# A change to a kernel

A Trainium2 kernel in raw Bass for eight cores. Each change is traced through the code before it is run; then its result is given, and at the end why.

## The inputs

From the reference program:

~~~python
kernel_name = 'mk_early_fusion_d2_tok_img768_r4_0912c6'
~~~

The reference program's inputs, by name, type and shape, before any split over the cores:

~~~text
x: float32 [32, 3, 64, 64]
txt: float32 [32, 77, 192]
L0_tok_W: float32 [192, 768]
L0_tok_b: float32 [192]
L0_attn_qkv_weight: float32 [576, 192]
L0_attn_qkv_bias: float32 [576]
L0_attn_proj_weight: float32 [192, 192]
L0_attn_proj_bias: float32 [192]
L0_ffn_gate_w: float32 [8, 192]
L0_ffn_shared_gate: float32 [2, 768, 192]
L0_ffn_shared_up: float32 [2, 768, 192]
L0_ffn_shared_down: float32 [2, 192, 768]
L0_ffn_routed_gate: float32 [8, 768, 192]
L0_ffn_routed_up: float32 [8, 768, 192]
L0_ffn_routed_down: float32 [8, 192, 768]
L1_attn_W_in: float32 [192, 1548]
L1_attn_conv_w: float32 [4, 1548]
L1_attn_theta_raw: float32 [1, 1, 12, 64, 1]
L1_attn_w_int_raw: float32 [1, 1, 6, 2, 64, 1]
L1_attn_decay_slopes: float32 [12]
L1_attn_score_scale: float32 [12]
L1_attn_score_bias: float32 [12]
L1_attn_phase_scale: float32 [12]
L1_attn_gated_norm_weight: float32 [1536]
L1_attn_W_readout: float32 [12, 128, 384]
L1_attn_W_gate: float32 [192, 1536]
L1_attn_W_out: float32 [2304, 192]
L1_ffn_ln1_g: float32 [192]
L1_ffn_ln1_b: float32 [192]
L1_ffn_qkv_w: float32 [576, 192]
L1_ffn_proj_w: float32 [192, 192]
L1_ffn_proj_b: float32 [192]
L1_ffn_ln2_g: float32 [192]
L1_ffn_ln2_b: float32 [192]
L1_ffn_gate_w: float32 [8, 192]
L1_ffn_gate_b: float32 [8]
L1_ffn_w1: float32 [8, 768, 192]
L1_ffn_b1: float32 [8, 768]
L1_ffn_w2: float32 [8, 192, 768]
L1_ffn_b2: float32 [8, 192]
~~~

## The kernel

This version passes the check below. Parts that the changes do not touch are left out, as marked.

~~~python
from contextlib import ExitStack, contextmanager
import numpy as np
import concourse.bass as bass
from concourse import mybir
F32 = mybir.dt.float32
BF16 = mybir.dt.bfloat16
I32 = mybir.dt.int32
ALU = mybir.AluOpType
ACT = mybir.ActivationFunctionType
X = mybir.AxisListType.X
NCORES = 8
BALL, NP_, NTXT, D = 32, 16, 77, 192
B = BALL // NCORES
L = NP_ + NTXT
T = B * L
TP = 124
TPG = 3
SPG = 4
GT = TP * TPG
G = T // GT
NTILE = T // TP
D1 = D - 128
KP = 768
HEADS, HD = 12, 16
HID, NE = 768, 8
IC = HID // 128
assert GT == SPG * L and G * GT == T and G == 1
class Core:
    def __init__(self, nc, ctx):
        self.nc = nc
        self.cleared = []
        self.stored = nc.alloc_semaphore("stored")
        self.H = self.sb(ctx, "H", [TP, NTILE * D])
        self.x0 = self.sb(ctx, "x0", [128, T])
        self.x1 = self.sb(ctx, "x1", [128, T])
        self.gmax = self.sb(ctx, "gmax", [128, 2])
        self.wmax = self.sb(ctx, "wmax", [128, 2])
        self.ident = self.sb(ctx, "ident", [128, 128])
        self.ones_row = self.sb(ctx, "ones_row", [1, 128])
        self.eps5 = self.sb(ctx, "eps5", [128, 1])
        self.eps6 = self.sb(ctx, "eps6", [128, 1])
        self.kbd = self.sb(ctx, "kbd", [128, HEADS // 4, SPG, 4, L])
        self.vo = self.sb(ctx, "vo", [L, SPG, HEADS, HD + 1])
        self.PS = ctx.enter_context(nc.psum_tensor("PS", [128, 8, 512], F32))
    def sb(self, ctx, name, shape, dt=F32):
        return ctx.enter_context(self.nc.sbuf_tensor(name, shape, dt))
    def keep_busy(self, pe, count):
        unit = self.ident[:, :].bitcast(BF16)
        for _ in range(count):
            pe.matmul(self.PS[:, 7, 0:256], unit[:, 0:128], unit[:, :], start=True, stop=True)
    def sem(self, ctx, name):
        self.sems.append(self.nc.alloc_semaphore(name))
        return self.sems[-1]
    @contextmanager
    def phase(self):
        self.sems = []
        with ExitStack() as ctx:
            yield ctx
        for sem in self.sems:
            self.nc.gpsimd.sem_clear(sem)
        self.nc.extend_free_semaphores([sem.num for sem in self.cleared])
        self.cleared = self.sems
# ... lines 63 to 65 left out
NST = NTT + NPT
# ... lines 67 to 72 left out
def embed(k, a, loads, mw, aw):
    nc = k.nc
    KC = KP // 128
    with k.phase() as ctx:
# ... lines 77 to 81 left out
        st = k.sb(ctx, "em_st", [128, NST + NTILE, 6])
        mv = k.sb(ctx, "em_mv", [128, NST + NTILE, 2])
        sd, rs, nb = (k.sb(ctx, "em_" + n, [128, NST + NTILE]) for n in ("sd", "rs", "nb"))
        xt = k.sb(ctx, "em_xt", [TP, NTILE, D])
# ... lines 86 to 93 left out
        stats = k.sem(ctx, "em_stats")
        aggr = [k.sem(ctx, f"em_aggr{g}") for g in range(4)]
# ... lines 96 to 101 left out
        turned = k.sem(ctx, "em_turned")
# ... lines 103 to 113 left out
        with nc.Block() as block:
            @block.sync
            def _(sp):
# ... lines 117 to 136 left out
            def _(po):
                po.memset(k.kbd[:, :, :, :, :], 0.0)
                for u in range(SPG):
                    po.memset(k.vo[:, u, :, HD:HD + 1], 1.0)
            @block.vector
            def _(v):
# ... lines 143 to 149 left out
                done = {"stats": 0, "halved": 0}
# ... lines 151 to 203 left out
            def _(pe):
# ... lines 205 to 229 left out
            def _(act):
                setup_scalar(act)
                def root(g):
                    lo, hi, p = groups[g]
                    act.wait_ge(aggr[g], hi - lo)
                    act.activation(sd[0:p, lo:hi], mv[0:p, lo:hi, 1], ACT.Sqrt, bias=k.eps5[0:p, :]).then_inc(sd_ready[g], 1)
                def sizes(g):
                    lo, hi, p = groups[g]
                    act.wait_ge(rs_ready[g], 1)
                    for x in range(lo, hi):
                        act.activation(size_of(g, slice(x - lo, x - lo + 1))[:, 0, :], tok[0:p, x, :], ACT.Abs,
                                       scale=rs[0:p, x:x + 1], bias=nb[0:p, x:x + 1]).then_inc(normed[g], 1)
# ... lines 242 to 246 left out
                for m in range(NPT):
                    act.wait_ge(mm, m + 1)
                    act.activation(tok[:, NTT + m, :], k.PS[:, m, 0:D], ACT.Copy).then_inc(ev, 1)
                sizes(TEXT1)
                root(IMAGE)
                root(OWN)
                sizes(IMAGE)
# ... lines 254 to 264 stand in the diff
        self.stats = k.sem(ctx, tag + "stats")
        self.aggr = k.sem(ctx, tag + "aggr")
        self.sd_ready = k.sem(ctx, tag + "sd_ready")
        self.rs_ready = k.sem(ctx, tag + "rs_ready")
# ... lines 269 to 289 stand in the diff
        for t in range(NTILE):
            dst = self.xt[:, t, :] if self.keep is None else self.keep[:, t * D:(t + 1) * D]
            v.tensor_scalar(dst, src[:, t * D:(t + 1) * D], mv[:, t * 2:t * 2 + 1],
                            self.rs[:, t:t + 1], ALU.subtract, ALU.mult).then_inc(self.xt_ready, 1)
    def tensor(self, pe):
        k = self.k
        for j in range(NTILE):
            pe.wait_ge(self.xt_ready, j + 1)
# ... lines 298 to 338 stand in the diff
    WQK = 2 * NC * 128
# ... lines 340 to 342 left out
    with k.phase() as ctx:
        w0, w1, p0, p1 = aw.w0, aw.w1, aw.p0, aw.p1
# ... lines 345 to 353 left out
        sm = k.sb(ctx, tag + "sm", [128, 16])
# ... lines 355 to 366 stand in the diff
            if count > 0:
                e.wait_ge(s[sem], count)
        def ready(e):
            e.wait_ge(aw.w_in, 16 * len(aw.loads))
# ... lines 371 to 378 left out
        with nc.Block() as block:
            @block.sync
            def _(sp):
                if inner:
                    inner.load(sp)
                if sync_work:
                    sync_work(sp)
            @block.gpsimd
            def _(po):
                po.memset(oT1[D1:128, :], 0.0).then_inc(s["rows_set"], 1)
                po.wait_ge(s["rows_set"], 1)
                po.memset(oT1[D1:D1 + 1, :], 1.0).then_inc(s["ones_set"], 1)
                po.wait_ge(s["ones_set"], 1)
                if pool_work:
                    if smooth:
                        po.wait_ge(s["smoothed"], 4)
                    pool_work(po)
            @block.vector
            def _(v):
# ... lines 398 to 403 stand in the diff
                        v.tensor_scalar(sm[0:n, 6 + c:7 + c], sm[0:n, 6 + c:7 + c], -0.65, None, ALU.mult).then_inc(s["smooth_sum"], 1)
                    v.wait_ge(s["smooth_sum"], 2)
                    for c, n in enumerate((128, D1)):
                        v.scalar_tensor_tensor(sm[0:n, 8 + c:9 + c], sm[0:n, 4 + c:5 + c], 0.35, sm[0:n, 6 + c:7 + c],
                                               ALU.mult, ALU.add).then_inc(s["smooth_sum"], 1)
# ... lines 409 to 423 left out
                def keep_k(c):
                    v.wait_ge(s["k_mm"], c + 1)
                    for j in (2, 3):
                        r = slice(32 * j, 32 * j + 32)
                        src = k.PS[r, KB[c], 0:GT].rearrange("p (s l) -> p s l", s=SPG)
# ... lines 429 to 458 left out
                normalise(SPG - 1)
# ... lines 460 to 472 stand in the diff
                        for q, src in ((0, k.gmax), (2, k.wmax)):
                            act.activation(sm[0:n, 4 + q + c:5 + q + c], src[0:n, c:c + 1], ACT.Ln).then_inc(s["smooth_ln"], 1)
                    act.wait_ge(s["smooth_sum"], 4)
                    for c, n in enumerate((128, D1)):
                        act.activation(sm[0:n, 10 + c:11 + c], sm[0:n, 8 + c:9 + c], ACT.Exp).then_inc(s["smooth_exp"], 1)
# ... lines 478 to 483 left out
                def keep_k(c):
                    act.wait_ge(s["k_mm"], c + 1)
                    for j in (0, 1):
                        r = slice(32 * j, 32 * j + 32)
                        src = k.PS[r, KB[c], 0:GT].rearrange("p (s l) -> p s l", s=SPG)
# ... lines 489 to 511 left out
                        turned_out(n // NC - 2)
# ... lines 513 to 522 stand in the diff
                ready(pe)
                def q_or_k(half, c):
                    wc = slice((half * NC + c) * 128, (half * NC + c + 1) * 128)
                    y = k.PS[:, (SB, KB)[half][c], 0:GT]
                    pe.matmul(y, w0[:, wc], k.x0[:, :], start=True, stop=False)
                    pe.matmul(y, w1[:, wc], k.x1[:, :], start=False, stop=True).then_inc(s[("q_mm", "k_mm")[half]], 1)
# ... lines 529 to 596 left out
class ExpertBuffers:
    def __init__(self, k, ctx, tag, up, down, n_up, gate, gate_b=None):
        self.up, self.down, self.n_up = up, down, n_up
        self.xh = k.sb(ctx, tag + "xh", [128, T], BF16)
        self.xl = k.sb(ctx, tag + "xl", [128, T], BF16)
        self.xr = k.sb(ctx, tag + "xr", [128, T], BF16)
        self.f0 = k.sb(ctx, tag + "f0", [128, SLOTS, n_up])
        self.f1 = k.sb(ctx, tag + "f1", [128, SLOTS, n_up])
        self.fd = k.sb(ctx, tag + "fd", [128, SLOTS, IC * D])
        self.ul, self.rl = (k.sb(ctx, tag + n, [128, SLOTS, n_up], BF16) for n in ("ul", "rl"))
        self.dl = k.sb(ctx, tag + "dl", [128, SLOTS, IC * D], BF16)
        self.w_in = [nc_sem(k, tag + f"w_in{h}") for h in range(SLOTS)]
        self.up_low = nc_sem(k, tag + "up_low")
        self.down_low = nc_sem(k, tag + "down_low")
        self.gate, self.gate_b = gate, gate_b
        self.g0 = k.sb(ctx, tag + "g0", [128, NE])
        self.g1 = k.sb(ctx, tag + "g1", [D1, NE])
        self.gbias = k.sb(ctx, tag + "gbias", [TP, NE])
        self.gate_in = nc_sem(k, tag + "gate_in")
        self.n_gate = 2 + (gate_b is not None)
# ... lines 617 to 622 left out
    def load(self, sp, e):
        h = e % SLOTS
        for dst, src in ((self.f0[:, h, :], self.up[e, 0:128, :]),
                         (self.f1[0:D1, h, :], self.up[e, 128:D, :]),
                         (self.f1[D1:2 * D1, h, :], self.up[e, 128:D, :]),
                         (self.fd[:, h, :].rearrange("p (c n) -> p c n", n=D),
                          self.down[e].rearrange("(c p) n -> p c n", p=128))):
            sp.dma_start(dst, src).then_inc(self.w_in[h], 16)
    def high(self, full, h, cols):
        return full[:, h, cols].bitcast(BF16)[:, 1::2]
    def low(self, po, e):
# ... lines 634 to 636 left out
        po.tensor_tensor(self.ul[:, h, :], self.f0[:, h, :], self.high(self.f0, h, every), ALU.subtract)
        po.tensor_tensor(self.rl[:, h, :], self.f1[:, h, :], self.high(self.f1, h, every), ALU.subtract).then_inc(self.up_low, 1)
        po.tensor_tensor(self.dl[:, h, :], self.fd[:, h, :], self.high(self.fd, h, slice(0, IC * D)), ALU.subtract).then_inc(self.down_low, 1)
# ... lines 640 to 647 stand in the diff
            k.sb(ctx, tag + n, [TP, NTILE, NE]) for n in ("lg", "pr", "key", "cand", "oh1", "oh2", "rank"))
# ... lines 649 to 654 left out
        self.x_high = k.sem(ctx, tag + "x_high")
        self.x_low = k.sem(ctx, tag + "x_low")
        self.done = 0
# ... lines 658 to 669 left out
    def load(self, sp):
        if self.b2 is not None:
            sp.dma_start(self.b2s[:, :, :], self.b2).then_inc(self.b2_in, 16)
    def logits(self, pe):
        k, eb = self.k, self.eb
# ... lines 675 to 691 left out
        pe.matmul(self.k.PS[0:TP, self.BANK, 0:D], self.cwT[:, :], self.b2s[:, t, :], start=True, stop=True).then_inc(self.b_mm, 1)
# ... lines 693 to 700 stand in the diff
        act.wait_ge(self.shifted, 1)
        act.activation(self.pr[:, :, :], self.pr[:, :, :], ACT.Exp).then_inc(self.exp_ready, 1)
    def turned_weights(self, act):
        act.wait_ge(self.cw_turned, 1)
        act.activation(self.cwT[:, :], self.k.PS[0:NTILE * NE, self.BANK, 0:TP], ACT.Copy).then_inc(self.cwT_ready, 1)
    def after(self, v, ins):
        self.done += 1
        ins.then_inc(self.step, 1)
        v.wait_ge(self.step, self.done)
    def shift(self, v):
        k, eb, lg = self.k, self.eb, self.lg
        for e in range(NE):
            ins = v.memset(self.rank[:, :, e], float(NE - e))
# ... lines 714 to 721 stand in the diff
            v.wait_ge(eb.gate_in, 16 * eb.n_gate)
            self.after(v, v.tensor_tensor(lg[:, :, :], lg[:, :, :], eb.gbias[:, :].unsqueeze(1).to_broadcast([TP, NTILE, NE]), ALU.add))
        self.after(v, v.tensor_reduce(self.r1[:, 0, :], lg[:, :, :], X, ALU.max))
        v.tensor_tensor(self.pr[:, :, :], lg[:, :, :], self.over(0), ALU.subtract).then_inc(self.shifted, 1)
# ... lines 726 to 731 left out
    def best(self, v, n):
        cand, oh = self.cand, (self.oh1, self.oh2)[n]
        src = self.pr if self.on_softmax else self.lg
        if n == 1:
            self.after(v, v.scalar_tensor_tensor(self.key[:, :, :], self.oh1[:, :, :], -1e30, src[:, :, :], ALU.mult, ALU.add))
            src = self.key
# ... lines 738 to 742 left out
    def weights(self, v):
# ... lines 744 to 751 left out
        if self.b2 is not None:
            v.sem_inc(self.cw_ready, 1)
    def add_biases(self, v, t):
# ... lines 755 to 761 stand in the diff
    LAG = 2
    NB = 3
    NCW = cw.shape[1] // NTILE
    GATE = (0, 1)
    UP = (2, 3) if gated else (0, 1, 2)
# ... lines 767 to 784 stand in the diff
        act_ready = k.sem(ctx, tag + "act_ready")
        hf_ready = k.sem(ctx, tag + "hf_ready")
        hi_ready = k.sem(ctx, tag + "hi_ready")
# ... lines 788 to 793 stand in the diff
        with nc.Block() as block:
            @block.sync
            def _(sp):
                norm.load(sp)
                router.load(sp)
                if b1 is not None:
                    sp.dma_start(b1s[:, :], b1).then_inc(b1_in, 16)
                for e in range(SLOTS, n_exp):
                    sp.wait_ge(down_mm, (e - SLOTS + 1) * IC)
# ... lines 803 to 808 stand in the diff
                    po.tensor_tensor(k.H[:, :], k.H[:, :], src[:, :], ALU.add).then_inc(added, 1)
                for e in range(SLOTS, n_exp):
                    eb.low(po, e)
                if pool_more:
                    pool_more(po)
            @block.tensor
            def _(pe):
                def first(e, c):
                    n = e * IC + c
                    h = e % SLOTS
                    if n == 0:
                        pe.wait_ge(router.x_high, 2)
                        pe.wait_ge(router.x_low, 2)
                    if c == 0:
                        pe.wait_ge(eb.w_in[h], 16 * eb.N_LOADS * (e // SLOTS + 1))
# ... lines 824 to 830 stand in the diff
                        y = k.PS[:, GATE[n % 2], 0:GT] if q < NQ - 1 else up_bank(n)
                        pe.matmul(y, uh, xh[:, :], start=True, stop=False)
                        pe.matmul(y, uh, xl[:, :], start=False, stop=False)
# ... lines 834 to 837 left out
                def second(e, c):
# ... lines 839 to 845 left out
                    for j in range(TPG):
                        if c == 0:
                            after(pe, y_added, (e - 2) * TPG + (2, 2, 3)[j])
                        y = down_tile(e, j)
                        t = slice(j * TP, (j + 1) * TP)
# ... lines 851 to 859 stand in the diff
                    first(e, c)
                    if b2 is not None and e == 1 and c < IC - 1:
# ... lines 862 to 867 left out
                for e, c in steps[-LAG:]:
# ... lines 869 to 877 stand in the diff
                act.preload_act_table(ACT.Silu if gated else ACT.Gelu)
                for e in range(n_exp):
                    for c in range(IC):
# ... lines 881 to 885 left out
                        else:
                            act.activation(up_bank(n), up_bank(n), ACT.Gelu,
                                           bias=b1s[:, e * IC + c:e * IC + c + 1]).then_inc(hf_ready, 1)
                        if b2 is not None and n == IC:
                            router.turned_weights(act)
# ... lines 891 to 900 stand in the diff
                        v.wait_ge(router.b_added, j + 1)
                    r = k.H[:, j * D:(j + 1) * D]
                    v.scalar_tensor_tensor(r, down_tile(e, j), cw[:, j * NCW + e:j * NCW + e + 1], r,
                                           ALU.mult, ALU.add).then_inc(y_added, 1)
                norm.vector(v)
                router.shift(v)
                for e in range(n_exp):
                    for c in range(IC):
# ... lines 909 to 923 left out
                        after(v, down_mm, n - NB + 1)
                        v.tensor_tensor(lo[:, c % NB, :], up_bank(n), hi[:, c % NB, :], ALU.subtract).then_inc(lo_ready, 1)
                        if e > 0 and 2 <= c < 2 + TPG:
# ... lines 927 to 932 stand in the diff
NZ = 1 + NKC + 2 * NQC
# ... lines 934 to 942 left out
class MixerWeights:
    def __init__(self, k, ctx, tag, a):
        sb = lambda n, shape: k.sb(ctx, tag + n, shape)
        self.wi0 = sb("wi0", [128, NWI * 128])
        self.wi1 = sb("wi1", [128, NWI * 128])
# ... lines 948 to 951 left out
        self.wo = sb("wo", [128, 3 * NKC, D])
# ... lines 953 to 971 left out
        for dst, src in self.small_loads:
            sp.dma_start(dst, src).then_inc(self.small_in, 16)
    def load_part(self, sp, part):
        for dst, src in (self.readout_loads, self.out_loads, self.in_loads, self.gate_loads)[part]:
            sp.dma_start(dst, src).then_inc(self.readout_in if part == 0 else self.w_in, 16)
    def scale(self, po):
# ... lines 978 to 987 left out
TH, WINT, PSC, TMP, PSA, STH, CBIAS, NSTH = range(8)
def mixer_setup(k, ctx, mw):
    par, hp, tw = mw.par, mw.hp, mw.tw
    s = {n: k.sem(ctx, "mm_" + n) for n in ("par_a", "par_v", "tw_a", "par_ready", "tw_ready")}
    def scalar(act):
        act.wait_ge(mw.small_in, 16 * len(mw.small_loads))
        act.activation(par[:, TH, :], par[:, TH, :], ACT.Sigmoid).then_inc(s["par_a"], 1)
        act.activation(par[:, PSA, :], par[:, PSC, :], ACT.Abs).then_inc(s["par_a"], 1)
        act.activation(par[:, STH, :], par[:, PSC, :], ACT.Sign).then_inc(s["par_a"], 1)
        act.activation(hp[:, 3:4], hp[:, 2:3], ACT.Abs).then_inc(s["tw_a"], 1)
        act.preload_act_table_set("natural_log_exp_and_others")
        act.activation(par[:, WINT, :], par[:, WINT, :], ACT.Exp).then_inc(s["par_a"], 1)
        act.wait_ge(s["tw_a"], 1)
        act.activation(hp[:, 4:5], hp[:, 3:4], ACT.Exp, scale=-1.0).then_inc(s["tw_a"], 1)
        act.wait_ge(s["tw_a"], 2)
        act.activation(hp[:, 5:6], hp[:, 4:5], ACT.Ln, bias=1.0).then_inc(s["par_a"], 1)
        act.wait_ge(s["tw_ready"], 1)
        act.activation(tw[:, :], tw[:, :], ACT.Exp, scale=hp[:, 7:8]).then_inc(s["tw_a"], 1)
        act.wait_ge(s["par_ready"], 2)
    def vector(v):
# ... lines 1008 to 1022 left out
        v.tensor_scalar(par[:, CBIAS, :], par[:, TH, :], -1.0, float(np.pi / 2), ALU.mult, ALU.add).then_inc(s["par_ready"], 1)
        v.wait_ge(s["par_v"], 6)
# ... lines 1025 to 1031 stand in the diff
    with k.phase() as ctx:
        wi0, wi1, wg0, wg1, wr, wo, cwt = mw.wi0, mw.wi1, mw.wg0, mw.wg1, mw.wr, mw.wo, mw.cwt
        par, hp, tw, ones, mean = mw.par, mw.hp, mw.tw, mw.ones, mw.mean
        sb = lambda n, *shape: k.sb(ctx, tag + n, [128, *shape])
# ... lines 1036 to 1041 left out
        yg = sb("yg", NKC, 2, GT)
# ... lines 1043 to 1045 left out
        sq = sb("sq", 2, 2, GT)
        z0, st, sa, pw, pd, iv = (sb(n, L) for n in ("z0", "st", "sa", "pw", "pd", "iv"))
# ... lines 1048 to 1060 stand in the diff
        CB = (0, 1, 6, 7, 0, 1, 6, 7, 0, 1, 6, 7, 6)
        CBPREV = tuple(max((j for j in range(i) if CB[j] == CB[i]), default=-1) for i in range(NZ))
# ... lines 1063 to 1065 left out
        WB, RT, RO, SS, RB, OB = 2, 3, (0, 4), 7, 2, (6, 3)
        out_tile = lambda j: k.PS[0:TP, OB[j // 2], (j % 2) * D:(j % 2 + 1) * D]
# ... lines 1068 to 1078 left out
        def after(e, sem, count):
            if count > 0:
                e.wait_ge(s[sem], count)
        def loaded(e):
            e.wait_ge(mw.w_in, 16 * len(mw.loads))
        with nc.Block() as block:
# ... lines 1085 to 1093 stand in the diff
                    after(pe, "z_taken", CBPREV[PLACE[m]] + 1)
                    if m == 0:
# ... lines 1096 to 1112 left out
                def spread(c, what):
# ... lines 1114 to 1147 left out
                def spread_scale():
                    pe.wait_ge(s["rs_ready"], 1)
                    for j in range(NTILE):
# ... lines 1151 to 1166 stand in the diff
                gate(0)
                conv(4)
# ... lines 1169 to 1192 left out
                for c in range(NKC):
# ... lines 1194 to 1202 left out
                    if c + 2 < NKC:
                        spread(c + 2, 1)
# ... lines 1205 to 1218 stand in the diff
                    act.activation(zdst(m), conv_out(m), ACT.Copy, scale=cwt[:, m, KS - 1:KS]).then_inc(s["tap_a"], 1)
# ... lines 1220 to 1243 left out
                def trig(c):
# ... lines 1245 to 1250 left out
                    act.activation(cs[:, c % 2, 1, :], r[:, c, :], ACT.Sin, scale=par[:, NSTH, c:c + 1],
                                   bias=par[:, STH, c:c + 1]).then_inc(s["trig_ready"], 1)
# ... lines 1253 to 1260 left out
                def keep(c, q):
# ... lines 1262 to 1325 left out
                for c in range(NKC):
# ... lines 1327 to 1343 left out
                    keep(c, 1)
                    if c == LAST:
                        tanh(0)
# ... lines 1347 to 1355 stand in the diff
                    n = 1 if m == 0 else SPG
# ... lines 1357 to 1421 left out
                def gated(c):
# ... lines 1423 to 1430 left out
                    v.tensor_tensor(yg[:, c, :, :], yg[:, c, :, :], rb.unsqueeze(1).to_broadcast([128, 2, GT]), ALU.mult).then_inc(s["gs_ready"], 1)
                    v.tensor_tensor(gr[:, c, :], gr[:, c, :], rb, ALU.mult).then_inc(s["gs_ready"], 1)
                def values(c):
                    v.wait_ge(s["th_ready"], 2 * c + 1)
                    v.scalar_tensor_tensor(yg[:, c, :, :], yg[:, c, :, :], 1.0, zz[:, c, :, :], ALU.add, ALU.mult).then_inc(s["y_ready"], 1)
                    v.wait_ge(s["th_ready"], 2 * c + 2)
                    v.scalar_tensor_tensor(gr[:, c, :], gr[:, c, :], 1.0, yr[:, c, :], ALU.add, ALU.mult).then_inc(s["y_ready"], 1)
# ... lines 1438 to 1454 left out
                v.tensor_reduce(ms[0:TP, :], k.PS[0:TP, SS, 400:400 + NKC * NTILE].rearrange("p (c j) -> p j c", j=NTILE),
                                X, ALU.add).then_inc(s["ms_ready"], 1)
                v.wait_ge(s["rt_ready"], 1)
                v.reciprocal(rs[0:TP, :], rt[0:TP, :]).then_inc(s["rs_ready"], 1)
                scaled(0)
                for c in range(NKC):
# ... lines 1461 to 1470 stand in the diff
                    po.wait_ge(s["az_ready"], c + 1)
                    po.tensor_scalar(dd[:, c, :], dd[:, c, :], par[:, TMP, c:c + 1], -1.0, ALU.mult, ALU.add).then_inc(s["d_ready"], 1)
                def refine(c):
                    po.wait_ge(s["r_ready"], c + 1)
                    po.tensor_tensor(dd[:, c, :], dd[:, c, :], r[:, c, :], ALU.mult).then_inc(s["e_ready"], 1)
                    po.wait_ge(s["e_ready"], 2 * c + 1)
                    po.tensor_scalar(dd[:, c, :], dd[:, c, :], 1.0, 2.0, ALU.mult, ALU.add).then_inc(s["e_ready"], 1)
                    po.wait_ge(s["e_ready"], 2 * c + 2)
                    po.tensor_tensor(r[:, c, :], dd[:, c, :], r[:, c, :], ALU.mult).then_inc(s["inv_ready"], 1)
                for c in range(NKC):
                    divisor(c)
                for c in range(EARLY):
                    refine(c)
                po.wait_ge(s["h_ready"], NKC)
                po.memset(k.kbd[:, :, :, :, :], 0.0)
def program(nc, a, out):
# ... lines 1487 to 1492 stand in the diff
            aw = AttentionWeights(k, part, "at1_", a["at1_w"], a["at1_proj"])
            def first_loads(sp):
                aw.load(sp)
            def expert_loads(sp):
                eb.load_gate(sp)
                for e in range(SLOTS):
                    eb.load(sp, e)
            def first_low(po):
# ... lines 1501 to 1534 stand in the diff
    def heads32(w):
# ... lines 1536 to 1628 left out
    for core in range(NCORES):
# ... lines 1630 to 1638 left out
~~~

## The check

Each version is built for the chip and then run in the instruction-level simulator with its race detector on. The run must end, and the outputs must be finite and agree with the reference within bounds. A version can fail by a data race, a semaphore race, a deadlock, NaN or inf, wrong values, a read of memory that it has not written, or a refusal by the build. The simulator fills memory that was never written with NaN and refuses most reads of bytes that still belong to an earlier tile.

## Change 1, to the kernel above

~~~diff
--- before.py
+++ after.py
@@ -254,11 +254,20 @@
                 act.wait_ge(x_turned, 1)
                 act.activation(k.x0[:, :], k.PS[:, 6, 0:GT], ACT.Copy)
                 act.activation(k.x1[0:D1, :], k.PS[0:D1, 7, 0:GT], ACT.Copy)
-class Norm:
-    def __init__(self, k, ctx, tag, src, xt, keep=None, gain=None):
-        self.k, self.src, self.xt, self.keep, self.gain = k, src, xt, keep, gain
+class Spread:
+    def __init__(self, k, ctx, tag):
         self.st = k.sb(ctx, tag + "st", [TP, NTILE * 6])
         self.mv = k.sb(ctx, tag + "mv", [TP, NTILE * 2])
+    def sums(self, v, src, t):
+        return v.bn_stats(self.st[:, t * 6:(t + 1) * 6], src[:, t * D:(t + 1) * D])
+    def aggregate(self, v, t):
+        return v.bn_aggr(self.mv[:, t * 2:t * 2 + 2], self.st[:, t * 6:t * 6 + 6])
+class Norm:
+    def __init__(self, k, ctx, tag, src, xt, keep=None, gain=None, spread=None):
+        self.k, self.src, self.xt, self.keep, self.gain = k, src, xt, keep, gain
+        self.known = spread is not None
+        self.spread = spread if self.known else Spread(k, ctx, tag)
+        self.st, self.mv = self.spread.st, self.spread.mv
         self.sd = k.sb(ctx, tag + "sd", [TP, NTILE])
         self.rs = k.sb(ctx, tag + "rs", [TP, NTILE])
         self.gb = k.sb(ctx, tag + "gb", [128, 4])
@@ -269,21 +278,23 @@
         self.xt_ready = k.sem(ctx, tag + "xt_ready")
         self.turned = k.sem(ctx, tag + "turned")
         self.gb_in = k.sem(ctx, tag + "gb_in")
-        self.x_ready = k.sem(ctx, tag + "x_ready")
+        self.x0_ready = k.sem(ctx, tag + "x0_ready")
+        self.x1_ready = k.sem(ctx, tag + "x1_ready")
     def load(self, sp):
         if self.gain:
             for n, ap in enumerate(self.gain):
                 sp.dma_start(self.gb[0:128, n:n + 1], ap[0:128, :]).then_inc(self.gb_in, 16)
                 sp.dma_start(self.gb[0:D1, n + 2:n + 3], ap[128:D, :]).then_inc(self.gb_in, 16)
     def vector(self, v, wait=None):
-        st, mv, src = self.st, self.mv, self.src
-        if wait is not None:
-            v.wait_ge(wait, NTILE)
-        for t in range(NTILE):
-            v.bn_stats(st[:, t * 6:(t + 1) * 6], src[:, t * D:(t + 1) * D]).then_inc(self.stats, 1)
-        v.wait_ge(self.stats, NTILE)
-        for t in range(NTILE):
-            v.bn_aggr(mv[:, t * 2:t * 2 + 2], st[:, t * 6:t * 6 + 6]).then_inc(self.aggr, 1)
+        mv, src = self.mv, self.src
+        if not self.known:
+            for t in range(NTILE):
+                if wait is not None:
+                    v.wait_ge(wait, t + 1)
+                self.spread.sums(v, src, t).then_inc(self.stats, 1)
+            for t in range(NTILE):
+                v.wait_ge(self.stats, t + 1)
+                self.spread.aggregate(v, t).then_inc(self.aggr, 1)
         v.wait_ge(self.sd_ready, 1)
         v.reciprocal(self.rs[:, :], self.sd[:, :]).then_inc(self.rs_ready, 1)
         v.wait_ge(self.rs_ready, 1)
@@ -298,41 +309,48 @@
             pe.transpose(k.PS[:, 0, j * TP:(j + 1) * TP], self.xt[:, j, 0:128], k.ident[0:TP, 0:TP])
             ins = pe.transpose(k.PS[0:D1, 1, j * TP:(j + 1) * TP], self.xt[:, j, 128:D], k.ident[0:TP, 0:TP])
         ins.then_inc(self.turned, 1)
-        k.keep_busy(pe, 8)
+        k.keep_busy(pe, 5)
         self.done(pe)
     def root(self, act):
-        act.wait_ge(self.aggr, NTILE)
+        if not self.known:
+            act.wait_ge(self.aggr, NTILE)
         act.activation(self.sd[:, :], self.mv[:, :].rearrange("p (t s) -> p t s", s=2)[:, :, 1], ACT.Sqrt,
                        bias=self.k.eps5[0:TP, :]).then_inc(self.sd_ready, 1)
-    def scalar(self, act):
+    def rows_a(self, act):
         k, gb = self.k, self.gb
-        self.root(act)
         if self.gain:
             act.wait_ge(self.gb_in, 64)
         act.wait_ge(self.turned, 1)
-        for c, (dst, n) in enumerate(((k.x0, 128), (k.x1, D1))):
-            if self.gain:
-                ins = act.activation(dst[0:n, :], k.PS[0:n, c, 0:GT], ACT.Identity,
-                                     scale=gb[0:n, 2 * c:2 * c + 1], bias=gb[0:n, 2 * c + 1:2 * c + 2])
-            else:
-                ins = act.activation(dst[0:n, :], k.PS[0:n, c, 0:GT], ACT.Copy)
-            ins.then_inc(self.x_ready, 1)
+        if self.gain:
+            act.activation(k.x0[:, :], k.PS[:, 0, 0:GT], ACT.Identity, scale=gb[:, 0:1], bias=gb[:, 1:2]).then_inc(self.x0_ready, 1)
+        else:
+            act.activation(k.x0[:, :], k.PS[:, 0, 0:GT], ACT.Copy).then_inc(self.x0_ready, 1)
+    def rows_b(self, v):
+        k, gb = self.k, self.gb
+        if self.gain:
+            v.wait_ge(self.gb_in, 64)
+        v.wait_ge(self.turned, 1)
+        if self.gain:
+            v.tensor_scalar(k.x1[0:D1, :], k.PS[0:D1, 1, 0:GT], gb[0:D1, 2:3], gb[0:D1, 3:4], ALU.mult, ALU.add).then_inc(self.x1_ready, 1)
+        else:
+            v.tensor_copy(k.x1[0:D1, :], k.PS[0:D1, 1, 0:GT]).then_inc(self.x1_ready, 1)
     def done(self, e):
-        e.wait_ge(self.x_ready, 2)
+        e.wait_ge(self.x0_ready, 1)
+        e.wait_ge(self.x1_ready, 1)
 class AttentionWeights:
-    def __init__(self, k, ctx, tag, w, proj):
+    def __init__(self, k, ctx, tag, w, proj, home=None):
         cols = w.shape[1]
-        self.w0 = k.sb(ctx, tag + "w0", [128, cols])
-        self.w1 = k.sb(ctx, tag + "w1", [128, cols])
-        self.p0 = k.sb(ctx, tag + "p0", [128, D])
-        self.p1 = k.sb(ctx, tag + "p1", [128, D])
+        if home is None:
+            home = [k.sb(ctx, tag + n, [128, cols + D]) for n in ("wp0", "wp1")]
+        self.w0, self.p0 = home[0][:, 0:cols], home[0][:, cols:cols + D]
+        self.w1, self.p1 = home[1][:, 0:cols], home[1][:, cols:cols + D]
         self.loads = [(self.w0[:, :], w[0:128, :]), (self.w1[:, :], w[128:256, :]), (self.p0[:, :], proj[0:128, :]),
                       (self.p1[:, :], proj[128:256, :])]
         self.w_in = nc_sem(k, tag + "w_in")
     def load(self, sp):
         for dst, src in self.loads:
             sp.dma_start(dst, src).then_inc(self.w_in, 16)
-def attention(k, tag, resid, aw, smooth=False, sync_work=None, pool_work=None, twice=None):
+def attention(k, tag, resid, aw, spread, smooth=False, sync_work=None, pool_work=None, twice=None):
     nc = k.nc
     NC = HEADS // 4
     NU = SPG * NC
@@ -355,12 +373,12 @@
         outer = inner = None
         if twice:
             rows = qT[0:TP, 0:2, :].rearrange("p a n -> p (a n)")[:, 0:NTILE * D].rearrange("p (t d) -> p t d", d=D)
-            outer = Norm(k, ctx, tag + "no_", k.H, None, keep=resid)
+            outer = Norm(k, ctx, tag + "no_", k.H, None, keep=resid, spread=spread)
             inner = Norm(k, ctx, tag + "ni_", resid, rows, gain=twice)
         names = ("smooth_ln", "smooth_sum", "smooth_exp", "smooth_cs", "smooth_inv", "smoothed",
                  "q_mm", "k_mm", "q_ev", "k_ev_a", "k_ev_v", "v_mm", "v_ev", "s_mm", "mx_ready",
                  "s_free", "p_ready", "p_turned", "pt_ready", "o_mm", "rz_ready", "o_ready", "o_turned", "ot_ready",
-                 "y_mm", "rows_set", "ones_set")
+                 "y_mm", "y_added", "stats", "rows_set", "ones_set")
         s = {n: k.sem(ctx, tag + n) for n in names}
         SB, KB, TB, TO, OB = (0, 1, 2), (3, 4, 5), (4, 5), 3, (6, 7)
         def after(e, sem, count):
@@ -398,6 +416,8 @@
                 if inner:
                     outer.vector(v)
                     inner.vector(v, wait=outer.xt_ready)
+                    inner.rows_b(v)
+                    inner.done(v)
                 if smooth:
                     v.wait_ge(s["smooth_ln"], 4)
                     for c, n in enumerate((128, D1)):
@@ -460,13 +480,17 @@
                 for j in range(TPG):
                     v.wait_ge(s["y_mm"], j + 1)
                     r = resid[:, j * D:(j + 1) * D]
-                    v.tensor_tensor(r, k.PS[0:TP, SB[j], 0:D], r, ALU.add)
+                    v.tensor_tensor(r, k.PS[0:TP, SB[j], 0:D], r, ALU.add).then_inc(s["y_added"], 1)
+                    v.wait_ge(s["y_added"], j + 1)
+                    spread.sums(v, resid, j).then_inc(s["stats"], 1)
+                    v.wait_ge(s["stats"], j + 1)
+                    spread.aggregate(v, j)
             @block.scalar
             def _(act):
                 if inner:
-                    act.preload_act_table(ACT.Sqrt)
                     outer.root(act)
-                    inner.scalar(act)
+                    inner.root(act)
+                    inner.rows_a(act)
                 if smooth:
                     act.preload_act_table_set("natural_log_exp_and_others")
                     for c, n in enumerate((128, D1)):
@@ -513,10 +537,11 @@
                 turned_p(NU - 1)
                 turned_out(SPG - 2)
                 turned_out(SPG - 1)
+                act.preload_act_table(ACT.Sqrt)
             @block.tensor
             def _(pe):
                 if inner:
-                    k.keep_busy(pe, 52)
+                    k.keep_busy(pe, 30)
                     inner.tensor(pe)
                 else:
                     k.keep_busy(pe, 36)
@@ -640,8 +665,8 @@
 def nc_sem(k, name):
     return k.nc.alloc_semaphore(name)
 class Router:
-    def __init__(self, k, ctx, tag, cw, on_softmax, eb, b2=None, n_cols=NE):
-        self.k, self.cw, self.on_softmax, self.eb, self.b2 = k, cw, on_softmax, eb, b2
+    def __init__(self, k, ctx, tag, cw, on_softmax, eb, norm, b2=None, n_cols=NE):
+        self.k, self.cw, self.on_softmax, self.eb, self.norm, self.b2 = k, cw, on_softmax, eb, norm, b2
         self.cwv = cw[:, :].rearrange("p (t e) -> p t e", e=n_cols)
         self.n_cols = n_cols
         self.lg, self.pr, self.key, self.cand, self.oh1, self.oh2, self.rank = (
@@ -693,8 +718,8 @@
     def scalar(self, act):
         k, eb = self.k, self.eb
         act.activation(eb.xh[:, :], k.x0[:, :], ACT.Copy).then_inc(self.x_high, 1)
+        act.wait_ge(self.norm.x1_ready, 1)
         act.activation(eb.xr[0:D1, :], k.x1[0:D1, :], ACT.Copy).then_inc(self.x_high, 1)
-        act.preload_act_table(ACT.Exp)
         act.wait_ge(self.l_mm, 1)
         act.activation(self.lg[:, :, :], k.PS[0:TP, self.BANK, 0:NTILE * NE].rearrange("p (t e) -> p t e", e=NE),
                        ACT.Copy).then_inc(self.l_ready, 1)
@@ -714,8 +739,11 @@
         self.after(v, ins)
         if self.n_cols > NE:
             self.after(v, v.memset(self.cwv[:, :, NE:self.n_cols], 0.5))
+        self.norm.rows_b(v)
+        v.wait_ge(self.x_high, 1)
+        v.tensor_tensor(eb.xl[:, :], k.x0[:, :], eb.xh[:, :], ALU.subtract).then_inc(self.x_low, 1)
+        self.norm.done(v)
         v.wait_ge(self.x_high, 2)
-        v.tensor_tensor(eb.xl[:, :], k.x0[:, :], eb.xh[:, :], ALU.subtract).then_inc(self.x_low, 1)
         v.tensor_tensor(eb.xr[D1:2 * D1, :], k.x1[0:D1, :], eb.xr[0:D1, :], ALU.subtract).then_inc(self.x_low, 1)
         v.wait_ge(self.l_ready, 1)
         if eb.gate_b is not None:
@@ -755,7 +783,7 @@
         v.wait_ge(self.b_mm, t + 1)
         r = self.k.H[:, t * D:(t + 1) * D]
         v.tensor_tensor(r, self.k.PS[0:TP, self.BANK, 0:D], r, ALU.add).then_inc(self.b_added, 1)
-def experts(k, tag, cw, n_exp, eb, gated, on_softmax, src, gain=None, add_in=False, b1=None, b2=None, sync_more=None,
+def experts(k, tag, cw, n_exp, eb, gated, on_softmax, src, spread, out=None, gain=None, add_in=False, b1=None, b2=None, sync_more=None,
             pool_more=None):
     nc = k.nc
     NQ = 2 if gated else 1
@@ -767,18 +795,18 @@
     DOWN = ((4, 5), (6, 7 if gated else 3))
     assert IC % NB == 0
     def up_bank(n):
-        return k.PS[:, UP[n % len(UP)], 0:GT]
+        return k.PS[:, 6 if gated and n == 2 else UP[n % len(UP)], 0:GT]
     def down_tile(e, j):
         return k.PS[0:TP, DOWN[e % 2][j // 2], (j % 2) * D:(j % 2 + 1) * D]
     with k.phase() as ctx:
         xh, xl, xr, f0, f1, fd, ul, rl, dl = eb.xh, eb.xl, eb.xr, eb.f0, eb.f1, eb.fd, eb.ul, eb.rl, eb.dl
-        router = Router(k, ctx, tag + "rt_", cw, on_softmax, eb, b2, NCW)
         b1s = k.sb(ctx, tag + "b1s", [128, n_exp * IC])
         sg = k.sb(ctx, tag + "sg", [128, 2, GT])
         hi = k.sb(ctx, tag + "hi", [128, NB, GT], BF16)
         lo = k.sb(ctx, tag + "lo", [128, NB, GT], BF16)
         norm = Norm(k, ctx, tag + "n_", src, sg[0:TP, :, :].rearrange("p a n -> p (a n)")[:, 0:NTILE * D].rearrange("p (t d) -> p t d", d=D),
-                    gain=gain)
+                    gain=gain, spread=spread)
+        router = Router(k, ctx, tag + "rt_", cw, on_softmax, eb, norm, b2, NCW)
         added = k.sem(ctx, tag + "added")
         b1_in = k.sem(ctx, tag + "b1_in")
         up_mm = k.sem(ctx, tag + "up_mm")
@@ -788,6 +816,8 @@
         lo_ready = k.sem(ctx, tag + "lo_ready")
         down_mm = k.sem(ctx, tag + "down_mm")
         y_added = k.sem(ctx, tag + "y_added")
+        tile_mm = k.sem(ctx, tag + "tile_mm")
+        stats = k.sem(ctx, tag + "stats")
         def after(e, sem, count):
             if count > 0:
                 e.wait_ge(sem, count)
@@ -803,6 +833,11 @@
                     eb.load(sp, e)
                     if sync_more and 4 <= e < 8:
                         sync_more(sp, e - 4)
+                if out is not None:
+                    for j in (0, 2):
+                        sp.wait_ge(y_added, (n_exp - 1) * TPG + j + 1)
+                        sp.dma_start(out[:, j, :], k.H[:, j * D:(j + 1) * D]).then_inc(k.stored, 16)
+                    sp.wait_ge(k.stored, 16 * TPG)
             @block.gpsimd
             def _(po):
                 if add_in:
@@ -824,7 +859,8 @@
                         pe.wait_ge(eb.up_low, e + 1)
                     if gated:
                         after(pe, act_ready, n - 1)
-                    after(pe, lo_ready, n - len(UP) + 1)
+                    if not (gated and n == 2):
+                        after(pe, lo_ready, n - len(UP) + 1)
                     for q in range(NQ):
                         w = slice(q * HID + c * 128, q * HID + (c + 1) * 128)
                         uh, rh = eb.high(f0, h, w), eb.high(f1, h, w)
@@ -851,9 +887,12 @@
                         pe.matmul(y, hi[:, c % NB, t], dh, start=(c == 0 and j != 1), stop=False)
                         pe.matmul(y, hi[:, c % NB, t], dl[:, h, w], start=False, stop=False)
                         ins = pe.matmul(y, lo[:, c % NB, t], dh, start=False, stop=(c == IC - 1 and j != 0))
-                    ins.then_inc(down_mm, 1)
+                        if n == n_exp * IC - 1:
+                            ins.then_inc(tile_mm, 1)
+                    if n < n_exp * IC - 1:
+                        ins.then_inc(down_mm, 1)
                 steps = [(e, c) for e in range(n_exp) for c in range(IC)]
-                k.keep_busy(pe, 28)
+                k.keep_busy(pe, 12)
                 norm.tensor(pe)
                 router.logits(pe)
                 for n, (e, c) in enumerate(steps):
@@ -869,9 +908,10 @@
                     second(e, c)
             @block.scalar
             def _(act):
-                act.preload_act_table(ACT.Sqrt)
-                norm.scalar(act)
-                norm.done(act)
+                norm.root(act)
+                act.preload_act_table(ACT.Exp)
+                norm.rows_a(act)
+                act.wait_ge(norm.x0_ready, 1)
                 router.scalar(act)
                 if b1 is not None:
                     act.wait_ge(b1_in, 16)
@@ -891,10 +931,18 @@
                         act.wait_ge(hf_ready, n + 1)
                         after(act, down_mm, n - NB + 1)
                         act.activation(hi[:, c % NB, :], up_bank(n), ACT.Copy).then_inc(hi_ready, 1)
+                if out is None:
+                    act.preload_act_table(ACT.Sqrt)
+                else:
+                    act.wait_ge(y_added, (n_exp - 1) * TPG + 2)
+                    act.dma_start(out[:, 1, :], k.H[:, D:2 * D]).then_inc(k.stored, 16)
             @block.vector
             def _(v):
                 def add(e, j):
-                    v.wait_ge(down_mm, (e + 1) * IC)
+                    if e < n_exp - 1:
+                        v.wait_ge(down_mm, (e + 1) * IC)
+                    else:
+                        v.wait_ge(tile_mm, j + 1)
                     if add_in and e == 0 and j == 0:
                         v.wait_ge(added, 1)
                     if b2 is not None and e == 1:
@@ -927,6 +975,15 @@
                             add(e - 1, c - 2)
                 for j in range(TPG):
                     add(n_exp - 1, j)
+                    if out is None and j > 0:
+                        v.wait_ge(y_added, (n_exp - 1) * TPG + j)
+                        spread.sums(v, k.H, j - 1).then_inc(stats, 1)
+                if out is None:
+                    v.wait_ge(y_added, n_exp * TPG)
+                    spread.sums(v, k.H, TPG - 1).then_inc(stats, 1)
+                    for j in range(TPG):
+                        v.wait_ge(stats, j + 1)
+                        spread.aggregate(v, j)
 KH, KQ, HH = 12, 6, 64
 NKC = KH // 2
 NQC = KQ // 2
@@ -1025,7 +1082,7 @@
         v.tensor_scalar(par[:, STH, :], par[:, NSTH, :], -1.0, None, ALU.mult).then_inc(s["par_ready"], 1)
         v.tensor_scalar(par[:, TMP, :], par[:, PSA, :], -1.0, None, ALU.mult)
     return scalar, vector
-def memory_mixer(k, tag, mw):
+def memory_mixer(k, tag, mw, spread, sync_work):
     nc = k.nc
     NWO = 3 * NKC
     LAST = NKC - 1
@@ -1048,13 +1105,14 @@
         wk = sb("wk", 2, L)
         ms, rt, rs = (sb(n, NTILE) for n in ("ms", "rt", "rs"))
         yr, gr = dd, r
-        norm = Norm(k, ctx, tag + "n_", k.H, yg[0:TP, 0, :, :].rearrange("p a n -> p (a n)")[:, 0:NTILE * D].rearrange("p (t d) -> p t d", d=D))
+        norm = Norm(k, ctx, tag + "n_", k.H, yg[0:TP, 0, :, :].rearrange("p a n -> p (a n)")[:, 0:NTILE * D].rearrange("p (t d) -> p t d", d=D),
+                    spread=spread)
         gt = k.kbd[:, :, :, :, :].rearrange("p c s j l -> p (c s j l)").rearrange("p (c i n) -> p c i n", c=NKC, i=2)
         names = ("sel_in", "z_mm", "tap_a", "tap_v", "z_taken", "z0_ready", "z_ready", "q_ready", "az_ready", "d_ready",
                  "sp_a", "sp_ready", "sp_v", "den_v", "wk_set", "wk_ready", "r_a", "r_ready", "e_ready", "inv_ready", "late_v",
                  "late_ready", "w_mm", "rt_mm", "trig_ready", "zw_ready", "aw_ready", "rot_ready", "run_v", "prod_ready", "f_ready",
                  "g_mm", "g_ready", "h_ready", "sq_ready", "ssq_mm", "ms_ready", "rt_ready", "rs_ready", "rsb_mm", "ro_mm", "kept",
-                 "gs_ready", "th_ready", "y_ready", "wo_mm")
+                 "gs_ready", "th_ready", "y_ready", "tile_mm", "h_added", "stats")
         s = {n: k.sem(ctx, tag + n) for n in names}
         ORDER = (1, 2, 3, 4, 5, 0, 6, 7, 8, 9, 10, 11, 12)
         PLACE = {m: i for i, m in enumerate(ORDER)}
@@ -1085,9 +1143,11 @@
             @block.sync
             def _(sp):
                 sp.dma_start(sel[:, :, :, :], mw.sel_dram).then_inc(s["sel_in"], 16)
+                sp.wait_ge(s["z_mm"], NZ)
+                sync_work(sp)
             @block.tensor
             def _(pe):
-                k.keep_busy(pe, 28)
+                k.keep_busy(pe, 10)
                 norm.tensor(pe)
                 loaded(pe)
                 def conv(m):
@@ -1151,16 +1211,14 @@
                         ins = pe.matmul(k.PS[:, RB, j * TP:(j + 1) * TP], rs[0:TP, j:j + 1].to_broadcast([TP, 128]),
                                         k.ident[0:TP, 0:TP], start=True, stop=True)
                     ins.then_inc(s["rsb_mm"], 1)
-                def out_product(c, q):
-                    if c == 0 and q == 0:
+                def out_product(n, j):
+                    c, q = divmod(n, 3)
+                    if n == 0 and j == 0:
                         pe.wait_ge(s["run_v"], 2 * NKC)
                     pe.wait_ge(s["y_ready"], 2 * c + (1, 1, 2)[q])
-                    n = 3 * c + q
-                    for j in range(TPG):
-                        t = slice(j * TP, (j + 1) * TP)
-                        y = yg[:, c, q, t] if q < 2 else gr[:, c, t]
-                        ins = pe.matmul(out_tile(j), y, wo[:, n, :], start=(n == 0 and j != 1), stop=(n == NWO - 1 and j != 0))
-                    ins.then_inc(s["wo_mm"], 1)
+                    t = slice(j * TP, (j + 1) * TP)
+                    y = yg[:, c, q, t] if q < 2 else gr[:, c, t]
+                    return pe.matmul(out_tile(j), y, wo[:, n, :], start=(n == 0 and j != 1), stop=(n == NWO - 1 and j != 0))
                 conv(1)
                 conv(2)
                 conv(3)
@@ -1205,14 +1263,18 @@
                     if c < LAST:
                         squares(c)
                 k.keep_busy(pe, 24)
-                for c in range(NKC):
-                    for q in range(3):
-                        out_product(c, q)
+                for n in range(NWO - 6):
+                    for j in range(TPG):
+                        out_product(n, j)
+                for j in range(TPG):
+                    for n in range(NWO - 6, NWO):
+                        ins = out_product(n, j)
+                    ins.then_inc(s["tile_mm"], 1)
             @block.scalar
             def _(act):
-                act.preload_act_table(ACT.Sqrt)
-                norm.scalar(act)
+                norm.root(act)
                 act.preload_act_table(ACT.Silu)
+                norm.rows_a(act)
                 loaded(act)
                 def tap(m):
                     act.wait_ge(s["z_mm"], PLACE[m] + 1)
@@ -1347,9 +1409,11 @@
                     keep(c, 2)
                 for c in range(1, NKC):
                     tanh(c)
+                act.preload_act_table(ACT.Sqrt)
             @block.vector
             def _(v):
                 norm.vector(v)
+                norm.rows_b(v)
                 loaded(v)
                 v.memset(wk[:, 1, 0:1], 0.0).then_inc(s["wk_set"], 1)
                 def taps(m):
@@ -1461,10 +1525,14 @@
                     if c + 1 < NKC:
                         scaled(c + 1)
                     values(c)
-                v.wait_ge(s["wo_mm"], NWO)
                 for j in range(TPG):
+                    v.wait_ge(s["tile_mm"], j + 1)
                     h = k.H[:, j * D:(j + 1) * D]
-                    v.scalar_tensor_tensor(h, out_tile(j), rs[0:TP, j:j + 1], h, ALU.mult, ALU.add)
+                    v.scalar_tensor_tensor(h, out_tile(j), rs[0:TP, j:j + 1], h, ALU.mult, ALU.add).then_inc(s["h_added"], 1)
+                    v.wait_ge(s["h_added"], j + 1)
+                    spread.sums(v, k.H, j).then_inc(s["stats"], 1)
+                    v.wait_ge(s["stats"], j + 1)
+                    spread.aggregate(v, j)
             @block.gpsimd
             def _(po):
                 def divisor(c):
@@ -1487,6 +1555,7 @@
     with ExitStack() as ctx:
         k = Core(nc, ctx)
         mw = MixerWeights(k, ctx, "mm_", a)
+        spread = Spread(k, ctx, "rows_")
         with ExitStack() as part:
             eb = ExpertBuffers(k, part, "ex1_", a["ex1_up"], a["ex1_down"], 2 * HID, a["rt1_gate"])
             cw = k.sb(part, "cw1", [TP, NTILE * (NE + 2)])
@@ -1501,34 +1570,24 @@
                 for e in range(SLOTS):
                     eb.low(po, e)
             embed(k, a, first_loads, mw, aw)
-            attention(k, "at1_", k.H, aw, smooth=True, sync_work=expert_loads, pool_work=first_low)
-            experts(k, "ex1_", cw, NE + 2, eb, True, True, k.H, sync_more=mw.load_part, pool_more=mw.scale)
-        memory_mixer(k, "mm_", mw)
+            attention(k, "at1_", k.H, aw, spread, smooth=True, sync_work=expert_loads, pool_work=first_low)
+            experts(k, "ex1_", cw, NE + 2, eb, True, True, k.H, spread, sync_more=mw.load_part, pool_more=mw.scale)
+        aw = AttentionWeights(k, None, "at2_", a["at2_w"], a["at2_proj"], home=(mw.wi0, mw.wi1))
+        memory_mixer(k, "mm_", mw, spread, aw.load)
         with ExitStack() as part:
             k.Zr = k.sb(part, "Zr", [TP, NTILE * D])
-            aw = AttentionWeights(k, part, "at2_", a["at2_w"], a["at2_proj"])
             eb = ExpertBuffers(k, part, "ex2_", a["ex2_up"], a["ex2_down"], HID, a["rt2_gate"], a["rt2_gate_b"])
             cw = k.sb(part, "cw2", [TP, NTILE * NE])
             def second_loads(sp):
-                aw.load(sp)
                 eb.load_gate(sp)
                 for e in range(SLOTS):
                     eb.load(sp, e)
             def second_low(po):
                 for e in range(SLOTS):
                     eb.low(po, e)
-            attention(k, "at2_", k.Zr, aw, sync_work=second_loads, pool_work=second_low, twice=(a["ln1_g"], a["ln1_b"]))
-            experts(k, "ex2_", cw, NE, eb, False, False, k.Zr, gain=(a["ln2_g"], a["ln2_b"]), add_in=True, b1=a["ex2_b1"], b2=a["ex2_b2"])
-        store(k, out)
-def store(k, out):
-    nc = k.nc
-    with k.phase() as ctx:
-        with nc.Block() as block:
-            @block.sync
-            def _(sp):
-                sp.dma_start(out.rearrange("b l d -> (b l) d").rearrange("(t p) d -> p t d", p=TP),
-                             k.H[:, :].rearrange("p (t d) -> p t d", d=D)).then_inc(k.stored, 16)
-                sp.wait_ge(k.stored, 16)
+            attention(k, "at2_", k.Zr, aw, spread, sync_work=second_loads, pool_work=second_low, twice=(a["ln1_g"], a["ln1_b"]))
+            experts(k, "ex2_", cw, NE, eb, False, False, k.Zr, spread,
+                    out=out.rearrange("b l d -> (b l) d").rearrange("(t p) d -> p t d", p=TP), gain=(a["ln2_g"], a["ln2_b"]), add_in=True, b1=a["ex2_b1"], b2=a["ex2_b2"])
 def layout(x):
     def col(v, n=1):
         return v.reshape(-1, n)
~~~

### Trace

1. The hunks, in order.
- `Spread` is split out of `Norm`: `st`, `mv`, `sums`, `aggregate`. `known` skips the statistics.
- `x_ready` becomes `x0_ready` and `x1_ready`. `scalar` becomes `rows_a` (ACT, bank 0) and `rows_b` (DVE, bank 1).
- `AttentionWeights` gets `home`: slices of two buffers.
- Attention: `y_added` and `stats` are added, with per-tile sums after the residual add. Table preloads move.
- Router: `x1_ready` wait on ACT, `rows_b` in `shift`, `xl` before `xr`.
- Experts: bank 6 for gated n == 2, no `lo_ready` wait there, `tile_mm` on the last step, sums or split stores at the end.
- Mixer: `sync_work` after `z_mm` NZ; the last six out products run tile by tile, with `tile_mm` for `wo_mm`.
- Program: one `Spread`, `at2_` weights in `mw.wi0` and `mw.wi1`, `store` removed.

2. Who writes `mv` before a known `Norm` reads it? Attention 1 ends with `spread.sums(v, resid, j)` after `wait_ge(s["y_added"], j + 1)`, then `aggregate` after `stats` j + 1, with resid = H. The experts of part 1 read H. They end with sums of H, which the mixer reads. The mixer's own sums of H serve `outer` in attention 2. That attention sums Zr, and the second experts take `src` = Zr. Each source matches its reader. The readers sit in the next block.

3. Does the vector-side read-after-write hold? The Trainium skill says the DRAIN does not make a same-engine read safe without a semaphore. Each link has one: add → `y_added` → sums → `stats` → aggregate. In the experts, sums of tile j - 1 wait for `(n_exp - 1) * TPG + j`, which counts that tile's add. For j = 1 and n_exp = 10 that is 28, the 28th add, tile 0 of expert 9. It closes there.

4. `inner` in attention 2 is not known. Its sums wait `xt_ready` at t + 1, and `outer` writes tile t with the (t + 1)th increment. `inner.root` waits `aggr` 3. `rows_a` and `rows_b` each wait `turned`, and PE's `done` needs one increment from each. ACT reaches `rows_a` without waiting on DVE's `rows_b`, so no cycle forms.

5. Router: DVE runs `rows_b`, then waits `x_high` 1. ACT gives this from x0 alone, after `x0_ready` 1. ACT then waits `x1_ready`, which DVE has already issued. `xr`'s lower half waits `x_high` 2. PE's `x_high` 2 and `x_low` 2 cover all four writes. There is no deadlock.

6. Gated n == 2 goes to bank 6 without `lo_ready`. Can Silu at n = 2 overwrite `sg[0]` before DVE has used it for n = 0? In the same ACT loop body `act.wait_ge(hf_ready, n + 1)` runs for n = 0 and n = 1 first, so `hf_ready` is at least 2. Gate bank 0 is held by `act_ready` n - 1 = 1. If the router's bank (left out) is 6, that same increment follows ACT's read of the logits. n = 4 reuses bank 2 after `lo_ready` 3, past n = 0. Bank 6 is next written by `second(1, 0)`, whose waits are left out. No failure shows here.

7. `down_mm` now stops at n_exp * IC - 1. The largest waits are (n_exp - SLOTS) * IC on sync, n - NB + 1 = n_exp * IC - 3, and (n_exp - 1) * IC in `add`. All are reachable.

8. The `at2_` loads overwrite `wi0` and `wi1` after `z_mm` NZ = 13, when every conv product is complete. Whether `cols + D` fits in NWI * 128 rests on a left-out line. The stores: sync sends tiles 0 and 2, ACT sends tile 1, each after its `y_added`, and sync waits 48 = 16 * 3. This is complete.

9. `tile_mm` in the experts. `down_tile(e, j)` is bank `DOWN[e % 2][j // 2]`, columns `(j % 2) * D`. For the gated run, e = 9 gives `DOWN[1] = (6, 7)`: tile 0 is bank 6 columns 0–191, tile 1 is bank 6 columns 192–383, tile 2 is bank 7. In the last `second`, after tile 0's products, `ins.then_inc(tile_mm, 1)` fires and PE goes straight on to tile 1 in bank 6. DVE holds only `v.wait_ge(tile_mm, j + 1)`, that is 1, then reads `down_tile(9, 0)` from bank 6. Partitions 0–123 are the same for both. Is anything between them? PE's printed code from j = 0 to j = 1 has a wait only for c == 0, and here c = 5. Nothing orders the read against tile 1's matmuls.

10. Do disjoint columns excuse it? The Trainium skill's PSUM page says a TensorE write and a VectorE read on one bank and quadrant collide even at disjoint columns, and that the hardware does not arbitrate. Before the change, DVE waited `down_mm` (e + 1) * IC, incremented after all three tiles, so PE had left bank 6. The surviving wait `(2, 2, 3)[j]` shows the pairing: tile 0's bank is free only after two adds. Tile 0's matmul also carries `stop=(c == IC - 1 and j != 0)`, so the bank's group is closed only by tile 1. DVE may now read before that.

11. The mixer repeats it. `OB = (6, 3)` and `out_tile` uses `OB[j // 2]`, so tiles 0 and 1 share bank 6. PE increments `tile_mm` after tile 0's n = 12..17, then issues six products for tile 1 into bank 6. DVE passes `tile_mm` 1 and reads `out_tile(0)` meanwhile. The removed `wo_mm` NWO wait was what kept them apart. The second experts do the same with `DOWN[1] = (6, 3)`, e = 7.

12. Attention's per-tile add reads `SB[j]`, three separate banks, so its `y_mm` waits carry no such fault.

13. Weighing: semaphore counts all resolve and no byte is read unwritten on the printed lines. The first fault met is at the end of the first experts: DVE's read of tile 0 in bank 6 beside PE's writes of tile 1 in bank 6. The mixer and the second experts would follow. The values read are themselves final, so the expected form is an unordered PSUM bank access rather than wrong numbers. The remaining doubt is whether the detector works by bank or by byte.

Verdict before the run: it fails with a data race (chance of passing: 14 in 100).

### Result

The version failed with a data race.

~~~text
PsumBankConflict: PSUM bank conflict (core 0): DVE READ(PS) and the earlier PE WRITE(PS) both use PSUM bank 6, partitions 0-31, and nothing orders them: the earlier instruction is PE instruction #1414 and engine DVE is only synchronized with PE instructions through #1411.
Prior Instruction I-2553 :  PE Matmult out=[dt.float32@PS_set+3264:[[4096, 124], [1, 192]]] in=[dt.bfloat16@ex1_fd_set+1921:[[6912, 128], [2, 192]], dt.bfloat16@ex1_lo_set+868:[[1116, 128], [1, 124]]] start_tensor_calc=False stop_tensor_calc=True tile_size=(128, 128) tile_position=(0, 0)  update:S[ex1_tile_mm]++1
Current Instruction I-3352 : DVE TensorScalarPtr wait:S[ex1_tile_mm]>=1 out=[dt.float32@H_set:[[576, 124], [1, 192]]] in=[dt.float32@PS_set+3072:[[4096, 124], [1, 192]], dt.float32@cw1_set+9:[[30, 124], [1, 1]], dt.float32@H_set:[[576, 124], [1, 192]]] op0=AluOpType.mult reverse0=False op1=AluOpType.add reverse1=False apply_transpose=False is_tensor_scalar_addr=False is_scalar_tensor_tensor=True is_tensor_tensor_scan=False negate_second_output=False  update:S[ex1_y_added]++1
~~~

## Trying a fix

Step 9 found this: PE #1414, a tile 1 matmul in bank 6 (PS+3264), is unordered against DVE's tile 0 read (PS+3072) behind `ex1_tile_mm` >= 1. Step 11's mixer and second experts repeat it. Tiles 0 and 1 must both wait for count 2.

~~~diff
--- before.py
+++ after.py
@@ -943,5 +943,5 @@
                         v.wait_ge(down_mm, (e + 1) * IC)
                     else:
-                        v.wait_ge(tile_mm, j + 1)
+                        v.wait_ge(tile_mm, (2, 2, 3)[j])
                     if add_in and e == 0 and j == 0:
                         v.wait_ge(added, 1)
@@ -1527,5 +1527,5 @@
                     values(c)
                 for j in range(TPG):
-                    v.wait_ge(s["tile_mm"], j + 1)
+                    v.wait_ge(s["tile_mm"], (2, 2, 3)[j])
                     h = k.H[:, j * D:(j + 1) * D]
                     v.scalar_tensor_tensor(h, out_tile(j), rs[0:TP, j:j + 1], h, ALU.mult, ALU.add).then_inc(s["h_added"], 1)
~~~

Count 2 comes after tile 1's last matmul, so PE has left bank 6 before DVE reads either of its tiles; tile 2 lies in bank 7 or 3. PE issues all three increments without waiting for these adds, so no cycle forms, and the third is ordered after the counted ones. The risk is a second fault in the mixer, attention 2 or the stores, which the first stop may have hidden; their printed waits show none. Chance of passing: 86 in 100.

The patched version passed the check.

The run confirms that count 2 clears the conflict, and the check found no second fault in the mixer, attention 2 or the stores; the patched version was not run on a chip. The patch cures the fault. It gives up the overlap of tile 0's add, and in the mixer of its statistics, with tile 1's products. It keeps the overlap with tile 2's products. Neither hunk was run alone, so the mixer's is not proven by itself.

## Why change 1 failed

The rule is the PSUM page of the Trainium skill: a TensorE write and a VectorE read on one bank and quadrant collide even at disjoint columns. Before the change, `down_mm` at `(e + 1) * IC` and `wo_mm` at `NWO` held the reads until all tiles were done. A chip can be harmed: where the two accesses overlap in time, the page gives `PSUM_COLLISION` and mostly wrong data for the colliding read.

The trace in hindsight. The trace's forecast was right. Step 9 decided it, by mapping tiles 0 and 1 to bank 6 and finding no wait between them; step 10 supplied the rule. The doubt in step 13, "whether the detector works by bank or by byte", is settled: the two accesses have disjoint columns and were refused by bank. Step 11's fault in the mixer was not reached by the failing version, which stopped earlier; the patched version changes its wait too. The second experts, also named there, share the repaired line in `add`. Steps 6 and 8 left points open on left-out lines (the waits of `second(1, 0)`, the width of `wi0`); the patched version keeps both, and the check accepted them.

To carry over. When one completion count for several PSUM tiles is split into a count per tile, work out each tile's bank: a read of one tile must be ordered against the TensorE writes of every other tile in that bank and quadrant, even at disjoint columns. Here the reader waits for those writes.
